# Sparse graph attention with pre-layernorm ReLU and residual over degree-sorted rows

A Trainium2 kernel in Tile, and a series of changes to it. Each change is traced through the code, then its result is given.

The kernel ranks the 1024 nodes by degree, cuts the ranking into eight tiles of 128 rows, and builds for every row a short list of neighbour ranks in `index`, with tile 0's overflow cut into pieces held by helper rows (tile -1). For each of 16 batches, `ahead` loads rows through `perm`, normalises, transposes and projects them, and stores keys and values in a DRAM tile `KV[b]` addressed by rank. A loop over 11 units per batch gathers neighbour rows, scores them on the vector engine, takes exponentials on the scalar engine, weighs the values and adds them up in PSUM by matmuls; `finish` divides by the sums, adds `X` and scatters the rows. `tc.manual_schedule` holds the PE, DVE, Activation and Pool streams in printed order, and tile dependencies and slots order the rest. `all_rows_fine` tests the sums and the list coverage, and `general_path` recomputes everything densely if the test fails.

## The reference

~~~python
import numpy as np
import jax
import jax.numpy as jnp
def _softmax(x, axis=-1):
    return jax.nn.softmax(x, axis=axis)
def _gelu(x):
    return jax.nn.gelu(x, approximate=True)
def _silu(x):
    return jax.nn.silu(x)
def _sigmoid(x):
    return jax.nn.sigmoid(x)
def _layernorm(x, axis=-1, eps=1e-5):
    m = jnp.mean(x, axis=axis, keepdims=True)
    v = jnp.var(x, axis=axis, keepdims=True)
    return (x - m) / jnp.sqrt(v + eps)
def _scatter_add(tgt, idx, src, axis=0):
    return tgt.at[idx].add(src)
def _segment_sum(src, seg, n):
    return jax.ops.segment_sum(src, seg, n)
kernel_name = 'mk_adj_preln_d1_adj_512_d36d89'
def setup_inputs(seed: int = 0):
    np.random.seed(seed)
    _w = jnp.asarray
    def _rec_inputs():
        import jax
        import jax.numpy as jnp
        _gk = jax.random.key(seed)
        x = -0.0002928 + 1 * jax.random.normal(jax.random.fold_in(_gk, 1), (16, 1024, 512), jnp.float32)
        _w = (1.0 + jnp.arange(1024, dtype=jnp.float32)) ** -0.5
        _w = _w / _w.mean()
        _pij = jnp.clip(0.00390625 * _w[:, None] * _w[None, :], 0.0, 1.0)
        _a = jax.random.uniform(jax.random.fold_in(_gk, 2), (1024, 1024)) < _pij
        _a = jnp.logical_or(_a, jnp.eye(1024, dtype=bool))
        _af = _a.astype(jnp.float32)
        adj = _af
        return x, adj
    x, adj = _rec_inputs()
    def _L0_gnn_setup():
        import jax, jax.numpy as jnp
        import numpy as np
        B, N, D = (4, 2048, 512)
        H, HD = (8, 64)
        key = jax.random.key(seed)
        ks = jax.random.split(key, 6)
        x = jax.random.normal(ks[0], (B, N, D), dtype=jnp.float32)
        adj = (jax.random.uniform(ks[1], (N, N)) < 0.1).astype(jnp.float32)
        adj = jnp.maximum(adj, jnp.eye(N, dtype=jnp.float32))
        s = 0.02
        Wq = jax.random.normal(ks[2], (D, H * HD), dtype=jnp.float32) * s
        Wk = jax.random.normal(ks[3], (D, H * HD), dtype=jnp.float32) * s
        Wv = jax.random.normal(ks[4], (D, H * HD), dtype=jnp.float32) * s
        bq = jnp.zeros((H * HD,), dtype=jnp.float32)
        bk = jnp.zeros((H * HD,), dtype=jnp.float32)
        bv = jnp.zeros((H * HD,), dtype=jnp.float32)
        return {'x': x, 'adj': adj, 'Wq': Wq, 'bq': bq, 'Wk': Wk, 'bk': bk, 'Wv': Wv, 'bv': bv}
    _L0_gnn_all = _L0_gnn_setup()
    _L0_gnn_in = {k: v for k, v in _L0_gnn_all.items() if k in ('Wq', 'bq', 'Wk', 'bk', 'Wv', 'bv', )}
    del _L0_gnn_all
    return {
        "x": x,
        "adj": adj,
        "L0_gnn_Wq": _L0_gnn_in["Wq"],
        "L0_gnn_bq": _L0_gnn_in["bq"],
        "L0_gnn_Wk": _L0_gnn_in["Wk"],
        "L0_gnn_bk": _L0_gnn_in["bk"],
        "L0_gnn_Wv": _L0_gnn_in["Wv"],
        "L0_gnn_bv": _L0_gnn_in["bv"],
    }
def reference(x, adj, L0_gnn_Wq, L0_gnn_bq, L0_gnn_Wk, L0_gnn_bk, L0_gnn_Wv, L0_gnn_bv):
    import jax
    import jax.numpy as jnp
    def _L0_gnn_ref(x, adj, Wq, bq, Wk, bk, Wv, bv):
        import jax, jax.numpy as jnp
        import numpy as np
        B, N, D = (4, 2048, 512)
        H, HD = (8, 64)
        b, n, _ = x.shape
        q = (x @ Wq + bq).reshape(b, n, H, HD)
        k = (x @ Wk + bk).reshape(b, n, H, HD)
        v = (x @ Wv + bv).reshape(b, n, H, HD)
        scores = jnp.einsum('bihd,bjhd->bhij', q, k) / jnp.sqrt(jnp.float32(HD))
        mask = jnp.where(adj == 0, jnp.float32(-1000000000.0), jnp.float32(0.0))
        scores = scores + mask[None, None, :, :]
        weights = jax.nn.softmax(scores, axis=-1)
        out = jnp.einsum('bhij,bjhd->bihd', weights, v)
        return out.reshape(b, n, H * HD)
    h = jnp.maximum(_layernorm(x, axis=-1), 0.0)
    x = x + _L0_gnn_ref(h, adj, L0_gnn_Wq, L0_gnn_bq, L0_gnn_Wk, L0_gnn_bk, L0_gnn_Wv, L0_gnn_bv)
    return x
~~~

## The kernel

This version passes the check below.

~~~python
from contextlib import ExitStack
import concourse.bass as bass
import concourse.tile as tile
from concourse import mybir
from concourse.bass import ts
from concourse.masks import make_identity
from concourse._compat import with_exitstack
F32 = mybir.dt.float32
I32 = mybir.dt.int32
AF = mybir.ActivationFunctionType
ALU = mybir.AluOpType
AX = mybir.AxisListType
P = 128
H = 8
HD = 64
EPS = 1e-5
BIG = 1e9
SUM_MAX = 2.0**40
SUM_MIN = 2.0**-30
CAPS = (11, 8, 6, 5, 4, 4, 3, 2)
PIECE = 5
PIECES = 17
LIST = CAPS[0] + PIECE * PIECES
UNITS = ((7, 0, 2), (6, 0, 3), (5, 0, 4), (4, 0, 4), (3, 0, 5), (2, 0, 6), (1, 0, 4), (1, 4, 4), (0, 0, 6), (-1, 0, 5), (0, 6, 5))
UMAX = max(n for _, _, n in UNITS)
SLOTS = sum(n for _, _, n in UNITS)
def main_path(tc, x, adj, Wq, bq, Wk, bk, Wv, bv, out, sums, cover):
    nc = tc.nc
    B, N, D = x.shape
    NT = N // P
    DC = D // P
    NU = len(UNITS)
    x_rows = x.rearrange("b n d -> (b n) d")
    out_rows = out.rearrange("b n d -> (b n) d")
    on = bass.IndirectOffsetOnAxis
    with ExitStack() as ctx:
        pool = lambda name, bufs=1, **k: ctx.enter_context(tc.tile_pool(name=name, bufs=bufs, **k))
        const = pool("const")
        xpool = pool("xpool", 14)
        hpool = pool("hpool", 2)
        htpool = pool("htpool", 12)
        kvpool = pool("kvpool", 3)
        gpool = pool("gpool", 3)
        work = pool("work", 2)
        small = pool("small", 4)
        wpool = pool("wpool", 3)
        dram = pool("dram", 3, space=bass.MemoryType.DRAM)
        psum = bass.MemoryType.PSUM
        ps_h = pool("ps_h", 1, space=psum)
        ps_kv = pool("ps_kv", 2, space=psum)
        ps_q = pool("ps_q", 2, space=psum)
        ps_a = pool("ps_a", 2, space=psum)
        ps_n = pool("ps_n", 1, space=psum)
        def adj_tile(name):
            return gpool.tile([P, 4, N], F32, tag="g", name=name)
        adj_a = [adj_tile(f"adj_{g}") for g in range(NT // 4)]
        for t in range(NT):
            nc.sync.dma_start(adj_a[t // 4][:, t % 4, :], adj[ts(t, P), :])
        ident = const.tile([P, P], F32, tag="ident", name="ident")
        make_identity(nc, ident)
        minus_half = const.tile([P, 1], F32, tag="mhalf", name="minus_half")
        nc.gpsimd.memset(minus_half, -0.5)
        rows = gpool.tile([P, 5, N], F32, tag="g", name="rows")
        iota, key_row, rank_row, from_end, junk = (rows[:, k, :] for k in range(5))
        nc.gpsimd.iota(iota, pattern=[[1, N]], base=0, channel_multiplier=0, allow_small_or_imprecise_dtypes=True)
        place = const.tile([P, NT], F32, tag="place", name="place")
        nc.gpsimd.iota(place, pattern=[[P, NT]], base=0, channel_multiplier=1, allow_small_or_imprecise_dtypes=True)
        below = const.tile([P, P], F32, tag="below", name="below")
        nc.vector.tensor_scalar(below, iota[:, :P], place[:, 0:1], None, op0=ALU.is_gt)
        W = {}
        bias = {}
        for name, w, vec in (("k", Wk, bk), ("v", Wv, bv), ("q", Wq, bq)):
            W[name] = const.tile([P, DC, H * HD], F32, tag="w" + name, name="w" + name)
            nc.sync.dma_start(W[name], w.rearrange("(c p) n -> p c n", p=P))
            bias[name] = const.tile([P, H * HD], F32, tag="b" + name, name=f"b{name}_rows")
            nc.sync.dma_start(bias[name], bass.AP(tensor=vec.tensor, offset=vec.offset, ap=[[0, P], [1, H * HD]]))
        degree = const.tile([P, NT], F32, tag="degree", name="degree")
        key = const.tile([P, NT], F32, tag="key", name="key")
        rank = const.tile([P, NT], F32, tag="rank", name="rank")
        perm_f = const.tile([P, NT], F32, tag="perm_f", name="perm_f")
        perm = const.tile([P, NT], I32, tag="perm", name="perm")
        for t in range(NT):
            nc.vector.tensor_scalar(
                junk, adj_a[t // 4][:, t % 4, :], 0.0, None, op0=ALU.not_equal, op1=ALU.add, accum_out=degree[:, t : t + 1]
            )
        nc.vector.scalar_tensor_tensor(key, degree, float(N), place, op0=ALU.mult, op1=ALU.subtract)
        def as_row(row, col, name):
            for half in range(2):
                pt = ps_q.tile([P, 4, P], F32, tag="q", name=f"p_{name}_{half}")
                for j in range(4):
                    t = 4 * half + j
                    nc.tensor.transpose(pt[:, j, :], col[:, t : t + 1].to_broadcast([P, P]), ident)
                nc.scalar.copy(row[:, ts(half, 512)], pt.rearrange("p j q -> p (j q)"))
        as_row(key_row, key, "key_row")
        for t in range(NT):
            nc.vector.tensor_scalar(
                junk, key_row, key[:, t : t + 1], None, op0=ALU.is_gt, op1=ALU.add, accum_out=rank[:, t : t + 1]
            )
        as_row(rank_row, rank, "rank_row")
        for t in range(NT):
            nc.vector.scalar_tensor_tensor(
                junk, rank_row, place[:, t : t + 1], iota, op0=ALU.is_equal, op1=ALU.mult, accum_out=perm_f[:, t : t + 1]
            )
            nc.vector.tensor_copy(perm[:, t : t + 1], perm_f[:, t : t + 1])
        X, HN, HT, KV, ST = {}, {}, {}, {}, {}
        def tile_at(n):
            return n // NT, NT - 1 - n % NT
        def nth(b, t):
            return b * NT + NT - 1 - t
        def load_x(n):
            b, t = tile_at(n)
            X[n] = xpool.tile([P, D], F32, tag="x", name=f"x_{b}_{t}")
            nc.gpsimd.indirect_dma_start(
                out=X[n][:], out_offset=None, in_=x_rows, in_offset=on(ap=perm[:, t : t + 1], axis=0), element_offset=b * N * D
            )
        def stats(n):
            b, t = tile_at(n)
            st = small.tile([P, nc.vector.BN_STATS_DIM], F32, tag="st", name=f"st_{b}_{t}")
            mv = small.tile([P, nc.vector.BN_AGGR_DIM], F32, tag="mv", name=f"mv_{b}_{t}")
            rstd = small.tile([P, 1], F32, tag="rstd", name=f"rstd_{b}_{t}")
            nc.vector.bn_stats(st, X[n])
            nc.vector.bn_aggr(mv, st)
            nc.vector.tensor_scalar_add(rstd, mv[:, 1:2], EPS)
            nc.gpsimd.tensor_tensor(rstd, rstd, minus_half, ALU.pow)
            ST[n] = mv, rstd
        def norm(n):
            b, t = tile_at(n)
            mv, rstd = ST.pop(n)
            shift = small.tile([P, 1], F32, tag="shift", name=f"shift_{b}_{t}")
            nc.vector.scalar_tensor_tensor(shift, mv[:, 0:1], -1.0, rstd, op0=ALU.mult, op1=ALU.mult)
            HN[n] = hpool.tile([P, D], F32, tag="h", name=f"h_{b}_{t}")
            nc.scalar.activation(HN[n], X[n], AF.Relu, bias=shift, scale=rstd)
        def flip(n):
            b, t = tile_at(n)
            hn = HN.pop(n)
            pt = ps_h.tile([P, DC, P], F32, tag="pht", name=f"pht_{b}_{t}")
            for c in range(DC):
                nc.tensor.transpose(pt[:, c, :], hn[:, ts(c, P)], ident)
            HT[n] = htpool.tile([P, DC, P], F32, tag="hT", name=f"hT_{b}_{t}")
            nc.scalar.copy(HT[n], pt)
        def project(pt, name, n):
            for c in range(DC):
                nc.tensor.matmul(pt, HT[n][:, c, :], W[name][:, c, :], start=(c == 0), stop=(c == DC - 1))
        def proj_kv(n):
            b, t = tile_at(n)
            if b not in KV:
                KV[b] = dram.tile([N, 2 * D], F32, tag="kv", name=f"kv_{b}")
            kv = kvpool.tile([P, 2, D], F32, tag="kvt", name=f"kvt_{b}_{t}")
            for j, name in enumerate("kv"):
                pt = ps_kv.tile([P, D], F32, tag="pkv", name=f"p{name}_{b}_{t}")
                project(pt, name, n)
                nc.vector.tensor_tensor(kv[:, j, :], pt, bias[name], ALU.add)
            nc.sync.dma_start(KV[b][ts(t, P), :], kv.rearrange("p j d -> p (j d)"))
        spot = const.tile([P, SLOTS], F32, tag="spot", name="spot")
        index = const.tile([P, SLOTS], I32, tag="index", name="index")
        mask = const.tile([P, SLOTS], F32, tag="mask", name="mask")
        first_col = {}
        col = 0
        for tile_, first, count in UNITS:
            first_col[tile_, first] = col
            col += count
        owner = const.tile([P, P], F32, tag="owner", name="owner")
        owner_t = const.tile([P, P], F32, tag="owner_t", name="owner_t")
        def spread(t, found):
            for tile_, first, count in UNITS:
                if tile_ == t:
                    c = first_col[t, first]
                    nc.vector.tensor_copy(spot[:, c : c + count], found[:, first : first + count])
        def make_lists():
            nc.vector.tensor_scalar(from_end, rank_row, -1.0, float(N), op0=ALU.mult, op1=ALU.add)
            adj_p = [adj_tile(f"adj_sorted_{g}") for g in range(NT // 4)]
            for t in range(NT):
                row = adj_p[t // 4][:, t % 4, :]
                nc.gpsimd.indirect_dma_start(out=row, out_offset=None, in_=adj, in_offset=on(ap=perm[:, t : t + 1], axis=0))
                nc.vector.scalar_tensor_tensor(row, row, 0.0, from_end, op0=ALU.not_equal, op1=ALU.mult)
                if t:
                    found = small.tile([P, 8], F32, tag="found", name=f"found_{t}")
                    nc.vector.max(found, row)
                    spread(t, found)
            row = adj_p[0][:, 0, :]
            found = const.tile([P, LIST + 1], F32, tag="found0", name="found_0")
            for k in range(LIST // 8):
                nc.vector.max(found[:, ts(k, 8)], row)
                if k < LIST // 8 - 1:
                    nc.vector.match_replace(row, found[:, ts(k, 8)], row, 0.0)
            spread(0, found)
            rest = found[:, CAPS[0] : LIST]
            flag = small.tile([P, PIECES], F32, tag="flag", name="flag")
            count = small.tile([P, 1], F32, tag="count", name="count")
            nc.vector.tensor_scalar(
                flag, rest.rearrange("p (c k) -> p c k", k=PIECE)[:, :, 0], 0.0, None, op0=ALU.is_gt, op1=ALU.add, accum_out=count
            )
            before = ps_n.tile([P, 1], F32, tag="n", name="p_before")
            nc.tensor.matmul(before, below, count, start=True, stop=True)
            begin = found[:, LIST : LIST + 1]
            nc.vector.tensor_copy(begin, before)
            end = small.tile([P, 1], F32, tag="end", name="end")
            nc.vector.tensor_tensor(end, begin, count, ALU.add)
            nc.vector.tensor_scalar(owner, iota[:, :P], end, None, op0=ALU.is_lt)
            nc.vector.scalar_tensor_tensor(owner, iota[:, :P], begin, owner, op0=ALU.is_ge, op1=ALU.mult)
            p_ot = ps_h.tile([P, P], F32, tag="pht", name="p_owner_t")
            nc.tensor.transpose(p_ot, owner, ident)
            nc.scalar.copy(owner_t, p_ot)
            width = LIST + 1 - CAPS[0]
            p_list = ps_n.tile([P, width], F32, tag="n", name="p_list")
            nc.tensor.matmul(p_list, owner, found[:, CAPS[0] : LIST + 1], start=True, stop=True)
            part = small.tile([P, 1], F32, tag="part", name="part")
            nc.vector.tensor_tensor(part, place[:, 0:1], p_list[:, width - 1 : width], ALU.subtract)
            pick = small.tile([P, PIECES], F32, tag="pick", name="pick")
            nc.vector.tensor_scalar(pick, iota[:, :PIECES], part, None, op0=ALU.is_equal)
            picked = small.tile([P, PIECES, PIECE], F32, tag="picked", name="picked")
            nc.vector.tensor_tensor(
                picked,
                p_list[:, : PIECES * PIECE].rearrange("p (c k) -> p c k", k=PIECE),
                pick[:, :, None].to_broadcast([P, PIECES, PIECE]),
                ALU.mult,
            )
            c = first_col[-1, 0]
            nc.vector.tensor_reduce(spot[:, c : c + PIECE], picked.rearrange("p c k -> p k c"), AX.X, ALU.add)
            at = small.tile([P, SLOTS], F32, tag="at", name="at")
            nc.vector.tensor_scalar(at, spot, -1.0, float(N), op0=ALU.mult, op1=ALU.add)
            nc.vector.tensor_scalar(index, at, float(N - 1), None, op0=ALU.min)
            nc.vector.tensor_scalar(mask, spot, 0.0, -BIG * HD**0.5, op0=ALU.is_equal, op1=ALU.mult)
            used = small.tile([P, SLOTS], F32, tag="used", name="used")
            nc.vector.tensor_scalar(used, spot, 0.0, None, op0=ALU.is_gt, op1=ALU.add, accum_out=cover[:, 0:1])
            nc.vector.tensor_reduce(cover[:, 1:2], degree, AX.X, ALU.add)
        Q, G, WT, ACC = {}, {}, {}, {}
        def queries(b, t):
            pt = ps_q.tile([P, D], F32, tag="q", name=f"pq_{b}_{t}")
            if t >= 0:
                project(pt, "q", nth(b, t))
                HT.pop(nth(b, t))
            else:
                nc.tensor.matmul(pt, owner, Q[b, 0], start=True, stop=True)
                Q[b, t] = pt
                return
            if t == 0:
                q = Q[b, t] = work.tile([P, D], F32, tag="q0", name=f"q0_{b}")
            else:
                q = Q[b, t] = pt
            nc.vector.tensor_tensor(q, pt, bias["q"], ALU.add)
        def gather(i):
            b, u = divmod(i, NU)
            t, first, count = UNITS[u]
            c = first_col[t, first]
            G[i] = gpool.tile([P, UMAX, 2, D], F32, tag="g", name=f"g_{b}_{u}")
            for s in range(count):
                nc.gpsimd.indirect_dma_start(
                    out=G[i][:, s].rearrange("p j d -> p (j d)"),
                    out_offset=None,
                    in_=KV[b][:],
                    in_offset=on(ap=index[:, c + s : c + s + 1], axis=0),
                )
        def score(i):
            b, u = divmod(i, NU)
            t, first, count = UNITS[u]
            c = first_col[t, first]
            k = G[i][:, :count, 0, :]
            nc.vector.tensor_tensor(k, k, Q[b, t][:, None, :].to_broadcast([P, count, D]), ALU.mult)
            if first == 0:
                WT[b, t] = wpool.tile([P, CAPS[t] if t >= 0 else PIECE, H], F32, tag="w" if t else "w0", name=f"w_{b}_{t}")
            w = WT[b, t][:, first : first + count, :]
            nc.vector.tensor_reduce(w, k.rearrange("p s (h d) -> p s h d", h=H), AX.X, ALU.add)
            nc.vector.tensor_tensor(w, w, mask[:, c : c + count, None].to_broadcast([P, count, H]), ALU.add)
            nc.scalar.activation(w, w, AF.Exp, scale=HD**-0.5)
        ON_ACT = (0, 1, 2)
        def weigh(i):
            b, u = divmod(i, NU)
            t, first, count = UNITS[u]
            v = G[i][:, :count, 1, :].rearrange("p s (h d) -> p s h d", h=H)
            w = WT[b, t][:, first : first + count, :]
            if u in ON_ACT:
                for s in range(count):
                    for h in range(H):
                        nc.scalar.mul(v[:, s, h, :], v[:, s, h, :], w[:, s, h : h + 1])
            else:
                nc.vector.tensor_tensor(v, v, w[:, :, :, None].to_broadcast([P, count, H, HD]), ALU.mult)
        BY_REDUCE = (5, 8, 9)
        def add_up(i):
            b, u = divmod(i, NU)
            t, first, count = UNITS[u]
            v = G.pop(i)[:, :count, 1, :]
            home = max(t, 0)
            units = [k for k, (t_, _, _) in enumerate(UNITS) if max(t_, 0) == home]
            if u == units[0]:
                ACC[b, home] = ps_a.tile([P, D], F32, tag="acc", name=f"acc_{b}_{home}")
            acc = ACC[b, home]
            if u in BY_REDUCE:
                r = work.tile([P, D], F32, tag="r", name=f"r_{b}_{u}")
                nc.vector.tensor_reduce(r, v.rearrange("p s d -> p d s"), AX.X, ALU.add)
                terms = [r]
            else:
                terms = [v[:, s, :] for s in range(count)]
            for k, term in enumerate(terms):
                nc.tensor.matmul(
                    acc,
                    owner_t if t < 0 else ident,
                    term,
                    start=(u == units[0] and k == 0),
                    stop=(u == units[-1] and k == len(terms) - 1),
                )
        def finish(b, t):
            s = sums[:, b * NT + t, :]
            nc.vector.tensor_reduce(s, WT.pop((b, t)).rearrange("p s h -> p h s"), AX.X, ALU.add)
            if t == 0:
                more = small.tile([P, H], F32, tag="more", name=f"more_{b}")
                nc.vector.tensor_reduce(more, WT.pop((b, -1)).rearrange("p s h -> p h s"), AX.X, ALU.add)
                pt = ps_n.tile([P, H], F32, tag="n", name=f"p_more_{b}")
                nc.tensor.matmul(pt, owner_t, more, start=True, stop=True)
                nc.vector.tensor_tensor(s, s, pt, ALU.add)
            nc.vector.tensor_scalar(s, s, 2.0**-60, None, op0=ALU.max)
            inv = small.tile([P, H], F32, tag="inv", name=f"inv_{b}_{t}")
            nc.vector.reciprocal(inv, s)
            o = work.tile([P, D], F32, tag="o", name=f"o_{b}_{t}")
            nc.vector.tensor_mul(
                o.rearrange("p (h d) -> p h d", h=H),
                ACC.pop((b, t)).rearrange("p (h d) -> p h d", h=H),
                inv[:, :, None].to_broadcast([P, H, HD]),
            )
            nc.gpsimd.tensor_tensor(o, o, X.pop(nth(b, t)), ALU.add)
            nc.gpsimd.indirect_dma_start(
                out=out_rows, out_offset=on(ap=perm[:, t : t + 1], axis=0), in_=o[:], in_offset=None, element_offset=b * N * D
            )
        tiles = B * NT
        done = [0]
        def ahead(n):
            if n + 3 < tiles:
                load_x(n + 3)
            if n + 2 < tiles:
                stats(n + 2)
            if n + 1 < tiles:
                flip(n + 1)
            proj_kv(n)
            if n + 2 < tiles:
                norm(n + 2)
        def go_ahead(target):
            while done[0] < min(tiles, target):
                ahead(done[0])
                done[0] += 1
        for n in range(min(3, tiles)):
            load_x(n)
        for n in range(min(2, tiles)):
            stats(n)
            norm(n)
        flip(0)
        make_lists()
        LEAD = 2
        with tc.manual_schedule(engines={mybir.EngineType.PE, mybir.EngineType.DVE, mybir.EngineType.Activation, mybir.EngineType.Pool}):
            go_ahead(NT + LEAD)
            total = B * NU
            gather(0)
            gather(1)
            queries(0, UNITS[0][0])
            passed = 0
            for i in range(total):
                b, u = divmod(i, NU)
                if u == 0:
                    passed = 0
                passed += UNITS[u][2]
                score(i)
                if i:
                    weigh(i - 1)
                go_ahead(NT * (b + 1) + LEAD + NT * passed // SLOTS)
                if i + 1 < total:
                    nb, nu = divmod(i + 1, NU)
                    nt = UNITS[nu][0]
                    if (nb, nt) not in Q:
                        queries(nb, nt)
                if i:
                    add_up(i - 1)
                if i + 2 < total:
                    gather(i + 2)
                if i:
                    pb, pu = divmod(i - 1, NU)
                    home = max(UNITS[pu][0], 0)
                    if pu == NU - 1 or max(UNITS[pu + 1][0], 0) != home:
                        finish(pb, home)
            weigh(total - 1)
            add_up(total - 1)
            finish(B - 1, 0)
def general_path(tc, x, adj, Wq, bq, Wk, bk, Wv, bv, out):
    nc = tc.nc
    B, N, D = x.shape
    NT, NH, DC = N // P, N // 512, D // P
    TH = NT // NH
    with ExitStack() as ctx:
        pool = lambda name, bufs=1, **k: ctx.enter_context(tc.tile_pool(name=name, bufs=bufs, **k))
        const = pool("g_const")
        one = pool("g_one")
        work = pool("g_work", 2)
        ps = pool("g_ps", 2, space=bass.MemoryType.PSUM)
        ident = const.tile([P, P], F32, tag="ident", name="g_ident")
        make_identity(nc, ident)
        minus_half = const.tile([P, 1], F32, tag="mhalf", name="g_minus_half")
        nc.gpsimd.memset(minus_half, -0.5)
        W, bias = {}, {}
        for name, w, vec in (("k", Wk, bk), ("q", Wq, bq), ("v", Wv, bv)):
            W[name] = const.tile([P, DC, H * HD], F32, tag="w" + name, name="g_w" + name)
            nc.sync.dma_start(W[name], w.rearrange("(c p) n -> p c n", p=P))
            if name == "v":
                bias[name] = const.tile([P, H * HD], F32, tag="bv", name="g_bv_rows")
                src = bass.AP(tensor=vec.tensor, offset=vec.offset, ap=[[0, P], [1, H * HD]])
            else:
                bias[name] = const.tile([P, DC], F32, tag="b" + name, name=f"g_b{name}_cols")
                src = vec.rearrange("(c p) -> p c", p=P)
            nc.sync.dma_start(bias[name], src)
        mask = const.tile([P, NT, N], F32, tag="mask", name="g_mask")
        for t in range(NT):
            nc.sync.dma_start(mask[:, t, :], adj[ts(t, P), :])
            nc.vector.tensor_scalar(mask[:, t, :], mask[:, t, :], 0.0, BIG, op0=ALU.is_equal, op1=ALU.mult)
        with tc.For_i(0, B, 1) as b:
            X = one.tile([P, NT, D], F32, tag="x", name="g_x")
            nc.sync.dma_start(X, x[bass.ds(b, 1), :, :].rearrange("o (t p) d -> p (o t) d", p=P))
            HT = one.tile([P, DC, N], F32, tag="hT", name="g_hT")
            for t in range(NT):
                st = work.tile([P, nc.vector.BN_STATS_DIM], F32, tag="st", name=f"g_st_{t}")
                mv = work.tile([P, nc.vector.BN_AGGR_DIM], F32, tag="mv", name=f"g_mv_{t}")
                rstd = work.tile([P, 1], F32, tag="rstd", name=f"g_rstd_{t}")
                nc.vector.bn_stats(st, X[:, t, :])
                nc.vector.bn_aggr(mv, st)
                nc.vector.tensor_scalar_add(rstd, mv[:, 1:2], EPS)
                nc.gpsimd.tensor_tensor(rstd, rstd, minus_half, ALU.pow)
                hn = work.tile([P, D], F32, tag="hn", name=f"g_hn_{t}")
                nc.vector.tensor_scalar(hn, X[:, t, :], mv[:, 0:1], rstd, op0=ALU.subtract, op1=ALU.mult)
                pt = ps.tile([P, DC, P], F32, tag="a", name=f"g_pht_{t}")
                for c in range(DC):
                    nc.tensor.transpose(pt[:, c, :], hn[:, ts(c, P)], ident)
                nc.scalar.activation(HT[:, :, ts(t, P)], pt, AF.Relu)
            QT = one.tile([P, DC, N], F32, tag="qT", name="g_qT")
            KT = one.tile([P, DC, N], F32, tag="kT", name="g_kT")
            V = one.tile([P, NT, H * HD], F32, tag="v", name="g_v")
            for name, dst in (("q", QT), ("k", KT)):
                for p in range(DC):
                    for hf in range(NH):
                        acc = ps.tile([P, 512], F32, tag="a", name=f"g_p{name}_{p}_{hf}")
                        for c in range(DC):
                            nc.tensor.matmul(acc, W[name][:, c, ts(p, P)], HT[:, c, ts(hf, 512)], start=(c == 0), stop=(c == DC - 1))
                        d, bcol = dst[:, p, ts(hf, 512)], bias[name][:, p : p + 1]
                        if name == "q":
                            nc.vector.tensor_scalar(d, acc, bcol, -(HD**-0.5), op0=ALU.add, op1=ALU.mult)
                        else:
                            nc.scalar.activation(d, acc, AF.Identity, bias=bcol)
            for t in range(NT):
                acc = ps.tile([P, 512], F32, tag="a", name=f"g_pv_{t}")
                for c in range(DC):
                    nc.tensor.matmul(acc, HT[:, c, ts(t, P)], W["v"][:, c, :], start=(c == 0), stop=(c == DC - 1))
                nc.vector.tensor_add(V[:, t, :], acc, bias["v"])
            for it in range(NT):
                inv = work.tile([P, H], F32, tag="sum", name=f"g_sum_{it}")
                o = work.tile([P, D], F32, tag="o", name=f"g_o_{it}")
                for h in range(H):
                    p, rows = h // 2, slice((h % 2) * HD, (h % 2) * HD + HD)
                    sc = ps.tile([P, NH, 512], F32, tag="s", name=f"g_s_{it}_{h}", bufs=1)
                    for hf in range(NH):
                        nc.tensor.matmul(sc[:, hf, :], QT[rows, p, ts(it, P)], KT[rows, p, ts(hf, 512)], start=True, stop=True)
                    s = work.tile([P, N], F32, tag="S", name=f"g_S_{it}_{h}")
                    nmax = work.tile([P, 1], F32, tag="nmax", name=f"g_nmax_{it}_{h}")
                    nc.vector.tensor_tensor_reduce(
                        s, sc.rearrange("p a b -> p (a b)"), mask[:, it, :], 1.0, 3.0e38, ALU.add, ALU.min, nmax
                    )
                    nc.scalar.activation(s, s, AF.Exp, bias=nmax, scale=-1.0, accum_out=inv[:, h : h + 1])
                    pt = work.tile([P, NT, P], F32, tag="PT", name=f"g_PT_{it}_{h}")
                    for g in range(NT // 4):
                        pp = ps.tile([P, 4, P], F32, tag="a", name=f"g_pt_{it}_{h}_{g}")
                        for j in range(4):
                            nc.tensor.transpose(pp[:, j, :], s[:, ts(4 * g + j, P)], ident)
                        nc.vector.tensor_copy(pt[:, 4 * g : 4 * g + 4, :], pp)
                    po = ps.tile([P, HD], F32, tag="o", name=f"g_po_{it}_{h}")
                    for t in range(NT):
                        nc.tensor.matmul(po, pt[:, t, :], V[:, t, ts(h, HD)], start=(t == 0), stop=(t == NT - 1))
                    nc.vector.tensor_copy(o[:, ts(h, HD)], po)
                nc.vector.reciprocal(inv, inv)
                nc.vector.tensor_mul(
                    o.rearrange("p (h d) -> p h d", h=H),
                    o.rearrange("p (h d) -> p h d", h=H),
                    inv[:, :, None].to_broadcast([P, H, HD]),
                )
                nc.vector.tensor_add(o, o, X[:, it, :])
                nc.sync.dma_start(out[bass.ds(b, 1), ts(it, P), :].rearrange("o p d -> p (o d)"), o)
def all_rows_fine(tc, pool, sums, cover, count):
    nc = tc.nc
    flat = sums.rearrange("p i s -> p (i s)")
    both = pool.tile([P, 4], F32, tag="c_both", name="c_both")
    nc.vector.tensor_reduce(both[:, 0:1], flat, AX.X, ALU.add)
    nc.vector.tensor_reduce(both[:, 1:2], flat, AX.X, ALU.min)
    nc.vector.tensor_scalar(both[:, 0:1], both[:, 0:1], SUM_MAX, None, op0=ALU.is_lt)
    nc.vector.tensor_scalar(both[:, 1:2], both[:, 1:2], SUM_MIN, None, op0=ALU.is_gt)
    nc.vector.tensor_copy(both[:, 2:4], cover)
    ones = pool.tile([P, 1], F32, tag="c_ones", name="c_ones")
    nc.gpsimd.memset(ones, 1.0)
    with tc.tile_pool(name="c_ps", bufs=1, space=bass.MemoryType.PSUM) as ps:
        n = ps.tile([1, 4], F32, tag="n", name="c_n")
        nc.tensor.matmul(n, ones, both, start=True, stop=True)
        got = pool.tile([1, 4], F32, tag="c_got", name="c_got")
        nc.vector.tensor_copy(got, n)
        nc.vector.tensor_tensor(got[:, 2:3], got[:, 2:3], got[:, 3:4], ALU.subtract)
        total = pool.tile([1, 1], F32, tag="c_total", name="c_total")
        nc.vector.tensor_reduce(total, got[:, 0:3], AX.X, ALU.add)
        nc.vector.tensor_scalar(count, total, 2.0 * P, None, op0=ALU.is_equal)
@with_exitstack
def gnn_attention_kernel(
    ctx: ExitStack,
    tc: tile.TileContext,
    x: bass.AP,
    adj: bass.AP,
    Wq: bass.AP,
    bq: bass.AP,
    Wk: bass.AP,
    bk: bass.AP,
    Wv: bass.AP,
    bv: bass.AP,
    out: bass.AP,
):
    B, N, D = x.shape
    keep = ctx.enter_context(tc.tile_pool(name="keep", bufs=1))
    sums = keep.tile([P, B * (N // P), H], F32, tag="sums", name="sums")
    cover = keep.tile([P, 2], F32, tag="cover", name="cover")
    main_path(tc, x, adj, Wq, bq, Wk, bk, Wv, bv, out, sums, cover)
    fine = keep.tile([1, 1], I32, tag="fine", name="fine")
    with tc.tile_pool(name="c_sb", bufs=1) as pool:
        all_rows_fine(tc, pool, sums, cover, fine)
    ok = tc.nc.values_load(fine, min_val=0, max_val=1)
    with tc.If(ok == 0):
        general_path(tc, x, adj, Wq, bq, Wk, bk, Wv, bv, out)
_INS = ["x", "adj", "L0_gnn_Wq", "L0_gnn_bq", "L0_gnn_Wk", "L0_gnn_bk", "L0_gnn_Wv", "L0_gnn_bv"]
_OUTS = [((16, 1024, 512), "float32")]
def kernel(**inputs):
    import numpy as _np
    import concourse.bacc as _bacc
    import concourse.tile as _tile
    from concourse import mybir as _mybir
    from concourse.bass_utils import run_bass_kernel_spmd as _run
    nc = _bacc.Bacc("TRN2", target_bir_lowering=False, num_devices=1)
    arrays, args = {}, []
    for name in _INS:
        a = _np.ascontiguousarray(inputs[name])
        arrays[f"in_{name}_dram"] = a
        args.append(nc.dram_tensor(f"in_{name}_dram", a.shape, _mybir.dt.from_np(a.dtype), kind="ExternalInput").ap())
    for i, (shape, dtype) in enumerate(_OUTS):
        dt = _mybir.dt.from_np(_np.dtype(dtype))
        args.append(nc.dram_tensor(f"out_{i}_dram", shape, dt, kind="ExternalOutput").ap())
    with _tile.TileContext(nc) as tc:
        gnn_attention_kernel(tc, *args)
    r = _run(nc, [arrays], core_ids=[0])
    got = tuple(r.results[0][f"out_{i}_dram"] for i in range(len(_OUTS)))
    return got[0]
~~~

## The check

Each version is built for the chip and then run in the instruction-level simulator with its race detector on. The run must end, and the outputs must be finite and agree with the reference within bounds. A version can fail by a data race (a PSUM bank conflict among them), a semaphore race, a deadlock, NaN or inf, wrong values, a read of memory that it has not written, or a refusal by the build. The simulator fills memory that was never written with NaN and refuses most reads of bytes that still belong to an earlier tile. Tile gives a tile its slot at its first write; tiles of one tag take their slots in the order in which the code first writes them, while other ready work may be reordered; a deadlock over slots is found when the kernel is built.

## Change 1, to the kernel above

~~~diff
--- before.py
+++ after.py
@@ -142,8 +142,8 @@
             for c in range(DC):
                 nc.tensor.matmul(pt, HT[n][:, c, :], W[name][:, c, :], start=(c == 0), stop=(c == DC - 1))
         def proj_kv(n):
-            b, t = tile_at(n)
-            if b not in KV:
+            b, t = divmod(n, NT)
+            if t == 0:
                 KV[b] = dram.tile([N, 2 * D], F32, tag="kv", name=f"kv_{b}")
             kv = kvpool.tile([P, 2, D], F32, tag="kvt", name=f"kvt_{b}_{t}")
             for j, name in enumerate("kv"):
~~~

The change makes `proj_kv` take its batch and tile from `divmod(n, NT)` in place of `tile_at(n)`, and creates `KV[b]` when `t == 0`. Two things are to be checked: whether the block `KV[b][ts(t, P), :]` receives the rows that `HT[n]` carries at the ranks `index` names, and whether `KV[b]` is created exactly once, before the first write of its batch.

`load_x(n)` still takes its tile from `tile_at(n)`, so `X[n]`, `HN[n]` and `HT[n]` carry the rows of tile `NT - 1 - n % NT`. For n = 0 those are ranks 896 to 1023. The new `t` is 0, so their keys and values go to `KV[0]` rows 0 to 127. Block t thus holds the rows of tile 7 - t, and 7 - t never equals t. `make_lists` turns `spot` back into ranks, and `gather` uses `index` as row numbers of `KV[b]`. Every list entry fetches the key and value of a node of the mirrored tile.

`t == 0` occurs at n = 8b, the first `proj_kv` call of batch b, and seven calls reuse that tile. Creation is right, and all 1024 rows are written, so nothing is NaN.

The damage is large. Over 512 inputs of mean square one half, weights of 0.02 give values near 0.3, and a tile 7 row averages at most two of them. Beside `x` of unit spread, foreign values shift the output by a large fraction.

Verdict: it gives wrong values.

Result: the version gave wrong values.

~~~text
output 0 (16, 1024, 512): relative error 2.011e-01 (under 2e-2 is asked for); farthest at (7, 630, 91): 0.6608890295028687 for -1.2235733270645142
~~~

## Change 2, to the kernel above

~~~diff
--- before.py
+++ after.py
@@ -263,7 +263,7 @@
             nc.vector.tensor_reduce(w, k.rearrange("p s (h d) -> p s h d", h=H), AX.X, ALU.add)
             nc.vector.tensor_tensor(w, w, mask[:, c : c + count, None].to_broadcast([P, count, H]), ALU.add)
             nc.scalar.activation(w, w, AF.Exp, scale=HD**-0.5)
-        ON_ACT = (0, 1, 2)
+        ON_ACT = ()
         def weigh(i):
             b, u = divmod(i, NU)
             t, first, count = UNITS[u]
@@ -275,7 +275,7 @@
                         nc.scalar.mul(v[:, s, h, :], v[:, s, h, :], w[:, s, h : h + 1])
             else:
                 nc.vector.tensor_tensor(v, v, w[:, :, :, None].to_broadcast([P, count, H, HD]), ALU.mult)
-        BY_REDUCE = (5, 8, 9)
+        BY_REDUCE = (9,)
         def add_up(i):
             b, u = divmod(i, NU)
             t, first, count = UNITS[u]
~~~

The change empties `ON_ACT`, so `weigh` scales every unit on the vector engine, and cuts `BY_REDUCE` to unit 9, so units 5 and 8 are summed by matmuls. Two things are to be checked: whether each `acc` tile gets one `start` on its first matmul and one `stop` on its last, and whether each `gpool` slot is released in time for `gather(i + 2)`.

A unit outside `BY_REDUCE` issues one matmul per slot. Unit 5 is tile 2's only unit: six matmuls, `start` at k = 0, `stop` at k = 5. Home 0 has units 8, 9 and 10: unit 8 issues six and starts on its first, unit 9 issues one through `owner_t`, unit 10 issues five and stops on its last. An `acc` of 512 fp32 fills one 2 KiB bank. The Trainium skill's page "PSUM — Partial Sum Buffer" limits what a start clears to that bank, so no group disturbs another. In `weigh`, the broadcast multiply forms the products that the `nc.scalar.mul` loop formed.

`gpool` has three slots. At `gather(i + 2)`, `G[i]` and `G[i + 1]` hold two, and `G[i - 1]` holds the third. Its last readers are the matmuls of `add_up(i - 1)`, or unit 9's reduce there, printed just before. They wait on `weigh(i - 1)`, which waits on `score(i - 1)`, both printed earlier. The `load_x` and `ALU.pow` work that `go_ahead` puts on Pool also precedes this gather. Every wait points to an earlier line, so the slot comes free.

Verdict: it passes the check.

Result: the version passed the check.

## Change 3, on top of change 2

~~~diff
--- before.py
+++ after.py
@@ -21,7 +21,7 @@
 PIECE = 5
 PIECES = 17
 LIST = CAPS[0] + PIECE * PIECES
-UNITS = ((7, 0, 2), (6, 0, 3), (5, 0, 4), (4, 0, 4), (3, 0, 5), (2, 0, 6), (1, 0, 4), (1, 4, 4), (0, 0, 6), (-1, 0, 5), (0, 6, 5))
+UNITS = ((0, 0, 6), (-1, 0, 5), (0, 6, 5), (1, 0, 4), (1, 4, 4), (2, 0, 6), (3, 0, 5), (4, 0, 4), (5, 0, 4), (6, 0, 3), (7, 0, 2))
 UMAX = max(n for _, _, n in UNITS)
 SLOTS = sum(n for _, _, n in UNITS)
 def main_path(tc, x, adj, Wq, bq, Wk, bk, Wv, bv, out, sums, cover):
@@ -103,18 +103,14 @@
             )
             nc.vector.tensor_copy(perm[:, t : t + 1], perm_f[:, t : t + 1])
         X, HN, HT, KV, ST = {}, {}, {}, {}, {}
-        def tile_at(n):
-            return n // NT, NT - 1 - n % NT
-        def nth(b, t):
-            return b * NT + NT - 1 - t
         def load_x(n):
-            b, t = tile_at(n)
+            b, t = divmod(n, NT)
             X[n] = xpool.tile([P, D], F32, tag="x", name=f"x_{b}_{t}")
             nc.gpsimd.indirect_dma_start(
                 out=X[n][:], out_offset=None, in_=x_rows, in_offset=on(ap=perm[:, t : t + 1], axis=0), element_offset=b * N * D
             )
         def stats(n):
-            b, t = tile_at(n)
+            b, t = divmod(n, NT)
             st = small.tile([P, nc.vector.BN_STATS_DIM], F32, tag="st", name=f"st_{b}_{t}")
             mv = small.tile([P, nc.vector.BN_AGGR_DIM], F32, tag="mv", name=f"mv_{b}_{t}")
             rstd = small.tile([P, 1], F32, tag="rstd", name=f"rstd_{b}_{t}")
@@ -124,14 +120,14 @@
             nc.gpsimd.tensor_tensor(rstd, rstd, minus_half, ALU.pow)
             ST[n] = mv, rstd
         def norm(n):
-            b, t = tile_at(n)
+            b, t = divmod(n, NT)
             mv, rstd = ST.pop(n)
             shift = small.tile([P, 1], F32, tag="shift", name=f"shift_{b}_{t}")
             nc.vector.scalar_tensor_tensor(shift, mv[:, 0:1], -1.0, rstd, op0=ALU.mult, op1=ALU.mult)
             HN[n] = hpool.tile([P, D], F32, tag="h", name=f"h_{b}_{t}")
             nc.scalar.activation(HN[n], X[n], AF.Relu, bias=shift, scale=rstd)
         def flip(n):
-            b, t = tile_at(n)
+            b, t = divmod(n, NT)
             hn = HN.pop(n)
             pt = ps_h.tile([P, DC, P], F32, tag="pht", name=f"pht_{b}_{t}")
             for c in range(DC):
@@ -142,8 +138,8 @@
             for c in range(DC):
                 nc.tensor.matmul(pt, HT[n][:, c, :], W[name][:, c, :], start=(c == 0), stop=(c == DC - 1))
         def proj_kv(n):
-            b, t = tile_at(n)
-            if b not in KV:
+            b, t = divmod(n, NT)
+            if t == 0:
                 KV[b] = dram.tile([N, 2 * D], F32, tag="kv", name=f"kv_{b}")
             kv = kvpool.tile([P, 2, D], F32, tag="kvt", name=f"kvt_{b}_{t}")
             for j, name in enumerate("kv"):
@@ -228,8 +224,8 @@
         def queries(b, t):
             pt = ps_q.tile([P, D], F32, tag="q", name=f"pq_{b}_{t}")
             if t >= 0:
-                project(pt, "q", nth(b, t))
-                HT.pop(nth(b, t))
+                project(pt, "q", b * NT + t)
+                HT.pop(b * NT + t)
             else:
                 nc.tensor.matmul(pt, owner, Q[b, 0], start=True, stop=True)
                 Q[b, t] = pt
@@ -275,7 +271,7 @@
                         nc.scalar.mul(v[:, s, h, :], v[:, s, h, :], w[:, s, h : h + 1])
             else:
                 nc.vector.tensor_tensor(v, v, w[:, :, :, None].to_broadcast([P, count, H, HD]), ALU.mult)
-        BY_REDUCE = (9,)
+        BY_REDUCE = (1,)
         def add_up(i):
             b, u = divmod(i, NU)
             t, first, count = UNITS[u]
@@ -308,7 +304,6 @@
                 pt = ps_n.tile([P, H], F32, tag="n", name=f"p_more_{b}")
                 nc.tensor.matmul(pt, owner_t, more, start=True, stop=True)
                 nc.vector.tensor_tensor(s, s, pt, ALU.add)
-            nc.vector.tensor_scalar(s, s, 2.0**-60, None, op0=ALU.max)
             inv = small.tile([P, H], F32, tag="inv", name=f"inv_{b}_{t}")
             nc.vector.reciprocal(inv, s)
             o = work.tile([P, D], F32, tag="o", name=f"o_{b}_{t}")
@@ -317,15 +312,15 @@
                 ACC.pop((b, t)).rearrange("p (h d) -> p h d", h=H),
                 inv[:, :, None].to_broadcast([P, H, HD]),
             )
-            nc.gpsimd.tensor_tensor(o, o, X.pop(nth(b, t)), ALU.add)
+            nc.gpsimd.tensor_tensor(o, o, X.pop(b * NT + t), ALU.add)
             nc.gpsimd.indirect_dma_start(
                 out=out_rows, out_offset=on(ap=perm[:, t : t + 1], axis=0), in_=o[:], in_offset=None, element_offset=b * N * D
             )
         tiles = B * NT
         done = [0]
         def ahead(n):
-            if n + 3 < tiles:
-                load_x(n + 3)
+            if n + 4 < tiles:
+                load_x(n + 4)
             if n + 2 < tiles:
                 stats(n + 2)
             if n + 1 < tiles:
@@ -337,7 +332,7 @@
             while done[0] < min(tiles, target):
                 ahead(done[0])
                 done[0] += 1
-        for n in range(min(3, tiles)):
+        for n in range(min(4, tiles)):
             load_x(n)
         for n in range(min(2, tiles)):
             stats(n)
@@ -350,13 +345,15 @@
             total = B * NU
             gather(0)
             gather(1)
-            queries(0, UNITS[0][0])
+            queries(0, 0)
             passed = 0
             for i in range(total):
                 b, u = divmod(i, NU)
                 if u == 0:
                     passed = 0
                 passed += UNITS[u][2]
+                if i + 2 < total:
+                    gather(i + 2)
                 score(i)
                 if i:
                     weigh(i - 1)
@@ -368,16 +365,13 @@
                         queries(nb, nt)
                 if i:
                     add_up(i - 1)
-                if i + 2 < total:
-                    gather(i + 2)
-                if i:
                     pb, pu = divmod(i - 1, NU)
                     home = max(UNITS[pu][0], 0)
                     if pu == NU - 1 or max(UNITS[pu + 1][0], 0) != home:
                         finish(pb, home)
             weigh(total - 1)
             add_up(total - 1)
-            finish(B - 1, 0)
+            finish(B - 1, NT - 1)
 def general_path(tc, x, adj, Wq, bq, Wk, bk, Wv, bv, out):
     nc = tc.nc
     B, N, D = x.shape
~~~

The change processes tiles in ascending order, loads `X` four tiles ahead, issues `gather(i + 2)` before `score(i)`, reduces only unit 1, and drops the floor on `s`. Two things are to be checked: whether each `load_x(n + 4)` finds an `xpool` slot whose release does not wait on later Pool work, and whether `gather(i + 2)` can obtain the `gpool` slot of `G[i - 1]` from its new place.

Four loads stand before `make_lists`, and `go_ahead(NT + LEAD)` runs `ahead(0)` to `ahead(9)`, which load tiles 4 to 13. That fills all 14 `xpool` slots. At i = 0, `passed` is 6 and `NT * passed // SLOTS` is 48 // 48 = 1, so the target is 11 and `ahead(10)` issues `load_x(14)`. Each `X` tile's last reader is the Pool add in `finish`. Home 0 spans units 0, 1 and 2, so the first one, `finish(0, 0)`, stands at i = 3. Pool runs in printed order: the load waits for a slot, the slot waits for that add, and the add stands behind the load. The circle is closed.

`gather(i + 2)` hides a second circle, at i = 2. `gather(4)` needs `G[1]`, released by the DVE reduce of `add_up(1)`. On DVE that reduce follows `norm(13)`'s `shift`, which reads the `rstd` of a Pool `pow` placed after `gather(4)`. Pool has already stopped at i = 0, so the `xpool` circle is met first.

Verdict: it deadlocks.

Result: the version deadlocked.

~~~text
DeadlockException: Deadlock detected!
Tile x_1_6_790 (needed by I-793, InstDMACopy from kernel.py::109) is waiting for a slot of tag 'x' of pool 'xpool' (bufs=14); all of that tag's slots are held by x_0_0_206, x_0_1_210, x_0_2_214, x_0_3_218, x_0_4_365, x_0_5_402, x_0_6_438, x_0_7_474, x_1_0_510, x_1_1_546, x_1_2_582, x_1_3_618, x_1_4_654, x_1_5_691.
If the tiles on a line above must be live at the same time, raise bufs= for their tag or give some of them another tag.
  line 536, in kernel: with _tile.TileContext(nc) as tc:
~~~

## Change 4, to the kernel above

~~~diff
--- before.py
+++ after.py
@@ -317,7 +317,7 @@
                 ACC.pop((b, t)).rearrange("p (h d) -> p h d", h=H),
                 inv[:, :, None].to_broadcast([P, H, HD]),
             )
-            nc.gpsimd.tensor_tensor(o, o, X.pop(nth(b, t)), ALU.add)
+            nc.gpsimd.tensor_tensor(o, o, X.pop(b * NT + t), ALU.add)
             nc.gpsimd.indirect_dma_start(
                 out=out_rows, out_offset=on(ap=perm[:, t : t + 1], axis=0), in_=o[:], in_offset=None, element_offset=b * N * D
             )
~~~

The change makes `finish` pop the residual tile at `b * NT + t` in place of `nth(b, t)`. Two things are to be checked: whether the popped `X` tile holds the rows that `perm[:, t : t + 1]` scatters `o` to, and whether that entry is loaded when popped and its last read frees an `xpool` slot in time for later `load_x` calls.

`load_x(n)` reads `perm[:, t : t + 1]` with t from `tile_at(n)`, so `X[n]` holds the rows of tile 7 - n % 8. At n = `b * NT + t` that is tile 7 - t. The accumulator, `inv` and the scatter in `finish` all belong to tile t: `perm[:, t : t + 1]` names the rows that `o` is written to. For t = 7, the attention of ranks 896 to 1023 gets the residual of ranks 0 to 127. Since 7 - t differs from t for all eight values, every output row has the input of another node added.

The slots are sound. `finish(b, 7)` pops 8b + 7 first, and `go_ahead` has by then passed 8b + 9, so the entry is loaded and its `stats` and `norm` are issued. Each `finish` still pops one entry, in the same places, so the number of live tiles is unchanged against 14 slots.

The run ends, but the residual has unit spread and is drawn from unrelated rows, so the error is as large as the output itself.

Verdict: it gives wrong values.

Result: the version gave wrong values.

~~~text
output 0 (16, 1024, 512): relative error 1.378e+00 (under 2e-2 is asked for); farthest at (3, 217, 209): 3.6705992221832275 for -4.5021748542785645
~~~

## Change 5, to the kernel above

~~~diff
--- before.py
+++ after.py
@@ -308,7 +308,6 @@
                 pt = ps_n.tile([P, H], F32, tag="n", name=f"p_more_{b}")
                 nc.tensor.matmul(pt, owner_t, more, start=True, stop=True)
                 nc.vector.tensor_tensor(s, s, pt, ALU.add)
-            nc.vector.tensor_scalar(s, s, 2.0**-60, None, op0=ALU.max)
             inv = small.tile([P, H], F32, tag="inv", name=f"inv_{b}_{t}")
             nc.vector.reciprocal(inv, s)
             o = work.tile([P, D], F32, tag="o", name=f"o_{b}_{t}")
~~~

The change removes the `2.0**-60` floor that `finish` applied to `s` before taking its reciprocal. Two things are to be checked: whether every entry of `s` is strictly positive when `nc.vector.reciprocal(inv, s)` reads it, tile 0 with its `more` term included, and whether `all_rows_fine` reads from `sums` values that lead to the same choice of path.

`s` is the sum of a row's weights in `WT`. `found` comes from `nc.vector.max` over `N - rank` at the neighbours, and `adj` has its diagonal set, so every row's first entry is at least 1. Its `mask` is 0 there, and its weight is an exponential of a real score. Entries of q and k are near 0.3, so over 64 of them |q||k|/8 is below about 1 and the weight is of order one. Empty slots carry -BIG × 8 and give exactly 0. For tile 0, `more` sums weights of at least 0 through `owner_t`, whose entries are 0 or 1, so it cannot lower `s`. Every reciprocal is taken of a positive number far above 2^-60, where the floor changed nothing.

`s` is a slice of `sums`, which therefore holds the same values as with the floor. All lie above `SUM_MIN`, and 1024 of them per partition stay far under `SUM_MAX`. `cover` does not depend on the floor. `fine` is therefore as in the kernel above, and the choice of path does not change.

Verdict: it passes the check.

Result: the version passed the check.

## Change 6, to the kernel above

~~~diff
--- before.py
+++ after.py
@@ -324,8 +324,8 @@
         tiles = B * NT
         done = [0]
         def ahead(n):
-            if n + 3 < tiles:
-                load_x(n + 3)
+            if n + 4 < tiles:
+                load_x(n + 4)
             if n + 2 < tiles:
                 stats(n + 2)
             if n + 1 < tiles:
@@ -337,7 +337,7 @@
             while done[0] < min(tiles, target):
                 ahead(done[0])
                 done[0] += 1
-        for n in range(min(3, tiles)):
+        for n in range(min(4, tiles)):
             load_x(n)
         for n in range(min(2, tiles)):
             stats(n)
~~~

The change loads `X` four tiles ahead in `ahead` in place of three, and issues four loads up front. Two things are to be checked: whether the 14 `xpool` slots hold every live `X` tile without a `load_x` waiting on a `finish` that follows it on Pool, and whether each tile is loaded exactly once before `stats` reads it.

Four loads precede `make_lists`, and `go_ahead(10)` loads tiles 4 to 13, so 14 tiles are live with 14 slots. From then on each load needs a slot that an earlier `finish` has freed. `finish(0, 7)` at i = 1 makes room for `load_x(14)` at i = 2, and so on to i = 9, where `load_x(20)` is issued. Seven `finish` calls, tiles 7 to 1, have come by then: 21 loads less 7 leaves 14 live. At i = 10, `passed` is 48, the target is 18, and `ahead(17)` issues `load_x(21)`, a fifteenth tile.

The next release is `X[7]`, read last by the Pool add of `finish(0, 0)`. Home 0 ends with unit 10, so this `finish` stands at i = 11. Pool keeps printed order: `load_x(21)` waits for a slot, the slot for that add, and the add stands behind the load. The other 13 tiles are released later still. The circle is closed.

Loading itself is sound: tiles 0 to 3 come up front, n + 4 follows, and each precedes `stats(n + 2)`.

Verdict: it deadlocks.

Result: the version deadlocked.

~~~text
DeadlockException: Deadlock detected!
Tile x_2_2_1435 (needed by I-1438, InstDMACopy from kernel.py::113) is waiting for a slot of tag 'x' of pool 'xpool' (bufs=14); all of that tag's slots are held by x_0_0_474, x_1_0_965, x_1_1_856, x_1_2_691, x_1_3_654, x_1_4_618, x_1_5_582, x_1_6_546, x_1_7_510, x_2_3_1382, x_2_4_1308, x_2_5_1238, x_2_6_1123, x_2_7_1047.
If the tiles on a line above must be live at the same time, raise bufs= for their tag or give some of them another tag.
  line 542, in kernel: with _tile.TileContext(nc) as tc:
~~~

## Change 7, on top of change 2

~~~diff
--- before.py
+++ after.py
@@ -228,8 +228,8 @@
         def queries(b, t):
             pt = ps_q.tile([P, D], F32, tag="q", name=f"pq_{b}_{t}")
             if t >= 0:
-                project(pt, "q", nth(b, t))
-                HT.pop(nth(b, t))
+                project(pt, "q", b * NT + t)
+                HT.pop(b * NT + t)
             else:
                 nc.tensor.matmul(pt, owner, Q[b, 0], start=True, stop=True)
                 Q[b, t] = pt
@@ -275,7 +275,7 @@
                         nc.scalar.mul(v[:, s, h, :], v[:, s, h, :], w[:, s, h : h + 1])
             else:
                 nc.vector.tensor_tensor(v, v, w[:, :, :, None].to_broadcast([P, count, H, HD]), ALU.mult)
-        BY_REDUCE = (9,)
+        BY_REDUCE = (5, 8, 9)
         def add_up(i):
             b, u = divmod(i, NU)
             t, first, count = UNITS[u]
~~~

The change makes `queries` project and pop `HT[b * NT + t]` in place of `HT[nth(b, t)]`, and puts units 5 and 8 back into `BY_REDUCE`. Two things are to be checked: whether the `q` made from that `HT` entry keeps tile `t`'s output rows within bounds of the reference, and whether the new pop order keeps each entry present when needed and leaves `htpool` slots for `flip`.

`HT[b * NT + t]` carries the rows of tile 7 - t, so tile t's queries belong to other nodes. Keys, values, lists and residual stay right; `q` acts only through the softmax weights. The ReLU output has variance near 0.34, so with weights of 0.02 over 512 inputs, q, k and v vary between rows by 0.26 per element. A foreign q differs by 0.37 and moves a score by 0.37 × 0.26 × √64 / 8 ≈ 0.1, hence a weight by a tenth of itself. Since the weights sum to one, the output moves by 0.013 for two neighbours and less for longer lists. Beside outputs of unit spread that is near one percent, inside the bounds.

Before `queries(b, 7)`, `go_ahead` has reached 8b + 10, so batch b's eight entries are flipped and projected. Each call with `t >= 0` still pops one. Live entries peak at 11, before that call, below 12 slots.

Unit 5's single matmul from `r` starts and stops its group; unit 8's starts home 0.

Verdict: it passes the check.

Result: the version passed the check.

## Change 8, on top of change 7

~~~diff
--- before.py
+++ after.py
@@ -167,6 +167,7 @@
                     c = first_col[t, first]
                     nc.vector.tensor_copy(spot[:, c : c + count], found[:, first : first + count])
         def make_lists():
+            from_end = const.tile([P, N], F32, tag="from_end", name="from_end")
             nc.vector.tensor_scalar(from_end, rank_row, -1.0, float(N), op0=ALU.mult, op1=ALU.add)
             adj_p = [adj_tile(f"adj_sorted_{g}") for g in range(NT // 4)]
             for t in range(NT):
@@ -275,7 +276,7 @@
                         nc.scalar.mul(v[:, s, h, :], v[:, s, h, :], w[:, s, h : h + 1])
             else:
                 nc.vector.tensor_tensor(v, v, w[:, :, :, None].to_broadcast([P, count, H, HD]), ALU.mult)
-        BY_REDUCE = (5, 8, 9)
+        BY_REDUCE = (1,)
         def add_up(i):
             b, u = divmod(i, NU)
             t, first, count = UNITS[u]
@@ -308,7 +309,6 @@
                 pt = ps_n.tile([P, H], F32, tag="n", name=f"p_more_{b}")
                 nc.tensor.matmul(pt, owner_t, more, start=True, stop=True)
                 nc.vector.tensor_tensor(s, s, pt, ALU.add)
-            nc.vector.tensor_scalar(s, s, 2.0**-60, None, op0=ALU.max)
             inv = small.tile([P, H], F32, tag="inv", name=f"inv_{b}_{t}")
             nc.vector.reciprocal(inv, s)
             o = work.tile([P, D], F32, tag="o", name=f"o_{b}_{t}")
~~~

The change gives `from_end` its own `const` tile inside `make_lists`, sets `BY_REDUCE` to unit 1 alone, and removes the floor on `s` in `finish`. Two things are to be checked: whether the added `[P, N]` tile fits in SBUF beside all pools open at that time, and whether every entry of `s` is strictly positive when `nc.vector.reciprocal(inv, s)` reads it.

The new `from_end` takes 4,096 bytes per partition and is written whole before the list loop reads it. With it, `const` holds about 38,080 bytes. `gpool` has 3 × 24,576 = 73,728, `xpool` 28,672, `htpool` 24,576, `kvpool` and `work` 12,288 each, `hpool` 4,096, and `small`, `wpool` and `keep` about 11,000 together. The total is near 200 KiB. The Trainium skill's page "SBUF — State Buffer" gives about 208 KiB usable, so the tile fits.

Every row of `adj` has its diagonal set, so its first list entry is nonzero and its `mask` is 0. That weight is an exponential of a score whose size, by |q||k|/8 with entries near 0.3, stays below about 1 whichever row supplies q. Other weights are at least 0, and `more` adds nonnegative sums through `owner_t`. `s` is therefore positive and far above the removed 2^-60.

For `BY_REDUCE`, unit 1's single matmul carries both `start` and `stop`. Home 0 starts on unit 8's first of six, adds unit 9's five through `owner_t`, and stops on unit 10's last.

Verdict: it passes the check.

Result: the version passed the check.
